# A change to a kernel

A Trainium2 kernel in raw Bass. Each change is traced through the code before it is run; then its result is given, and at the end why.

## The inputs

From the reference program:

~~~python
kernel_name = 'mk_flamingo_gated_d1_seqx_r8_d154a9'
~~~

The reference program's inputs, by name, type and shape:

~~~text
x: float32 [8, 128, 512]
ctx_4096: float32 [8, 128, 512]
mask_1x1xSxS2_bk0: bool [1, 1, 128, 128]
g_xattn: float32 [1]
g_ffn: float32 [1]
L0_xattn_Wq: float32 [512, 4096]
L0_xattn_Wk: float32 [512, 1024]
L0_xattn_Wv: float32 [512, 1024]
L0_xattn_Wo: float32 [4096, 512]
L0_ffn_gate_qweight: int32 [64, 1376]
L0_ffn_gate_scales: float16 [4, 1376]
L0_ffn_gate_zeros: int32 [4, 172]
L0_ffn_up_qweight: int32 [64, 1376]
L0_ffn_up_scales: float16 [4, 1376]
L0_ffn_up_zeros: int32 [4, 172]
L0_ffn_down_qweight: int32 [172, 512]
L0_ffn_down_scales: float16 [11, 512]
L0_ffn_down_zeros: int32 [11, 64]
~~~

## The kernel

This version passes the check below. Parts that the changes do not touch are left out, as marked.

~~~python
from contextlib import ExitStack
import numpy as np
import concourse.bass as bass
from concourse import mybir
ALU = mybir.AluOpType
ACT = mybir.ActivationFunctionType
F32 = mybir.dt.float32
F32R = mybir.dt.float32r
F16 = mybir.dt.float16
U32 = mybir.dt.uint32
U8 = mybir.dt.uint8
AX_X = mybir.AxisListType.X
P = 128
B = 8
T = 128
C = 512
# ... lines 17 to 20 left out
GC = HG * D
# ... lines 22 to 25 left out
PACK = 8
WORDS = C // PACK
HALF = B // 2
ATTN_MULT = 0.08838834764831845
# ... lines 30 to 37 stand in the diff
TAIL = SLOTS - B
AHEAD = HALF
SHIFT = TAIL + 2
def wait(eng, s, n):
    if not isinstance(n, int) or n > 0:
        eng.wait_ge(s, n)
# ... lines 44 to 47 left out
def flamingo_block(nc, x, ctx_in, mask, g_xattn, g_ffn, Wq, Wk, Wv, Wo,
                   gate_q, gate_s, gate_z, up_q, up_s, up_z, down_q, down_s, down_z,
                   cos_sin_t, nibble, out):
    with ExitStack() as here:
        at = [SBUF_BASE]
        def over(name, shape, dt, offset):
            return nc.alloc_sbuf_tensor_at(name, shape, dt, offset=offset)
        def sb(name, shape, dt):
            offset = at[0]
            at[0] += (int(np.prod(shape[1:])) * BYTES[dt] + 31) // 32 * 32
            return over(name, shape, dt, offset)
        def ps(name, shape):
            return here.enter_context(nc.psum_tensor(name, shape, F32))
        def sem(name):
            return here.enter_context(nc.semaphore(name))
        acc = sb("acc", [P, B, C], F32)
        xT_hi = sb("xT_hi", [P, KT, B, T], F32R)
        xT_lo = sb("xT_lo", [P, KT, B, T], F32R)
        def split_buffers(name, shape):
            hi = sb(f"{name}_hi", shape, F32R)
            raw = over(f"{name}_raw", shape, F32, at[0])
# ... lines 69 to 71 left out
        wq_hi, wq_lo, wq_raw = zip(*[split_buffers(f"wq{h}", [P, KT, D]) for h in range(HG)])
# ... lines 73 to 76 left out
        wo_at = [at[0]]
        wo_0 = split_buffers("wo0", [P, HG, C])
        cT_hi_at = at[0]
        cT_hi, cT_lo, cT_raw = split_buffers("cT", [P, KT, B, T])
# ... lines 81 to 84 left out
        r_tot = sb("r_tot", [P, GC], F32)
        wo_at.append(at[0])
        wo_1 = split_buffers("wo1", [P, HG, C])
        wo_hi, wo_lo, wo_raw = zip(wo_0, wo_1)
        kT_hi = sb("kT_hi", [P, 2, HALF, T], F32R)
        kT_lo = sb("kT_lo", [P, 2, HALF, T], F32R)
# ... lines 91 to 95 left out
        qT_hi, qT_lo = zip(*[(sb(f"qT_hi{half}", [P, HALF, HG, T], F32R), sb(f"qT_lo{half}", [P, HALF, HG, T], F32R))
                             for half in range(2)])
        q_sin = sb("q_sin", [P, HALF * T], F32)
        k_sin = sb("k_sin", [P, HALF * T], F32)
        share = sb("share", [P, C], F32)
        stats = sb("stats", [P, B, 6], F32)
# ... lines 102 to 107 stand in the diff
        table_load = sb("table_load", [P, 1], F32)
        nib = sb("nib", [P, 1 + PACK], U32)
        k_tab = sb("k_tab", [P, 2, T], F32)
        q_tab = sb("q_tab", [P, 2, T], F32)
        mask_bytes = sb("mask_bytes", [P, T // 4], U32)
        mask_f = sb("mask_f", [P, T], F32)
        keep = mask_f
        keepT = sb("keepT", [P, T], F32)
        seen = sb("seen", [P, 1], F32)
        live = sb("live", [P, 1], F32)
        dead = sb("dead", [P, 1], F32)
        fold = sb("fold", [P, P], F32)
        partial = sb("partial", [P, GC // 32], F32)
        r_small = sb("r_small", [P, GC // 32], F32)
        live_rows = over("live_rows", [P, T], F32, wo_at[1])
# ... lines 123 to 129 stand in the diff
        scales = over("scales", [P, 2, 2, C], F16, wq_at + 6 * C * 4)
        zeros = over("zeros", [P, 2, 3 * C], U8, wk_at)
        gate_s16 = over("gate_s16", [P, NT, KT], F16, wk_at + 6 * C)
        gate_s32 = over("gate_s32", [P, 2, KT], F32, wk_at + 6 * C + 128)
        w_full = over("w_full", [P, 2, 2, C], F32, wv_at)
        gate_int = over("gate_int", [P, 2, KT, P], F32R, wo_at[0])
        up_hi = over("up_hi", [P, 2, KT, P], F32R, wo_at[0] + 2 * C * 4)
        up_lo = over("up_lo", [P, 2, KT, P], F32R, wo_at[0] + 4 * C * 4)
        first_sum = over("first_sum", [P, 2, C], F32, wo_at[0] + 6 * C * 4)
        wd_hi = over("wd_hi", [P, NT * C], F32R, cT_hi_at)
        wd_lo = over("wd_lo", [P, NT * C], F32R, cT_hi_at + NT * C * 4)
        later_sum = over("later_sum", [P, 2, C], F32, q_at)
        gate_sum = over("gate_sum", [P, 2, C], F32, q_at + 2 * C * 4)
        xn2t = over("xn2t", [P, 2, C], F32, q_at + 4 * C * 4)
        silu = over("silu", [P, 2, C], F32, q_at + 8 * C * 4)
        inner = over("inner", [P, 2, C], F32, q_at + 10 * C * 4)
        h_hi = over("h_hi", [P, 2, C], F32R, q_at + 12 * C * 4)
        h_lo = over("h_lo", [P, 2, C], F32R, q_at + 14 * C * 4)
        y16 = over("y16", [P, 2, C], F16, wq_at)
        kept_hi = over("kept_hi", [P, NT * C], F32R, wo_at[1])
        kept_lo = over("kept_lo", [P, NT * C], F32R, wo_at[1] + NT * C * 4)
# ... lines 151 to 160 left out
        x_banks = [ps_o[:], ps_pv[:], ps_tot[:]]
# ... lines 162 to 165 left out
        def by_seq(bank):
            return bank.rearrange("p (b t) -> p b t", b=HALF)
        def by_k(bank):
            return bank.rearrange("p (k t) -> p k t", k=KT)
        def four(tensor, k, half):
            return tensor[:, k, half * HALF:(half + 1) * HALF, :].rearrange("p b t -> p (b t)")
# ... lines 172 to 174 left out
        ld_wq = [sem(f"ld_wq{h}") for h in range(HG)]
        ld_wv0 = [sem("ld_wv0_a"), sem("ld_wv0_b")]
        ld_wk, ld_wv = sem("ld_wk"), sem("ld_wv")
        ld_wo = [sem(f"ld_wo{par}") for par in range(2)]
# ... lines 179 to 184 stand in the diff
        wq_rounded, wq_split = sem("wq_rounded"), sem("wq_split")
        wk_rounded, wk_split = sem("wk_rounded"), sem("wk_split")
        wv_rounded, wv_split = sem("wv_rounded"), sem("wv_split")
        wo_rounded, wo_split = sem("wo_rounded"), sem("wo_split")
# ... lines 189 to 196 left out
        p_turned, p_summed, r_spread, fold_done = sem("p_turned"), sem("p_summed"), sem("r_spread"), sem("fold_done")
# ... lines 198 to 222 left out
        def parts_of(s):
# ... lines 224 to 226 left out
            parts = {0: [("wo", g, 3)], 1: [("wv", (g + 1) // 2, 0), ("wv", (g + 1) // 2, 1)] if g % 2 else [],
                     2: [("wq", g + 1, 0)], 3: [("wq", g + 1, 1)], 4: [("wq", g + 1, 2), ("wk", g + 1, 0)],
# ... lines 229 to 251 left out
        with nc.Block() as block:
            @block.sync
            def _(sp):
                def load_wq(g, h):
                    if g > 0:
                        sp.wait_ge(q_done, (g - 1) * B + HALF + h + 1)
                    n = g * HG + h
                    sp.dma_start(wq_raw[h][:], wq_v[:, :, n * D:(n + 1) * D]).then_inc(ld_wq[h], 16)
                def load_wk(g):
                    wait(sp, k_done, 2 * g)
                    sp.dma_start(wk_raw[:], wk_v[:, :, g * D:(g + 1) * D]).then_inc(ld_wk, 16)
                def load_wv(p):
                    wait(sp, v_done, p * B)
                    sp.dma_start(wv_raw[:], wv_v[:, :, 2 * p * D:2 * (p + 1) * D]).then_inc(ld_wv, 16)
                def load_wo(g):
                    wait(sp, o_done, (g - 1) * B)
                    sp.dma_start(wo_raw[g % 2][:], wo_v[:, g * HG:(g + 1) * HG, :]).then_inc(ld_wo[g % 2], 16)
                def load_ctx(b):
                    sp.dma_start(cT_raw[:, :, b, :], ctx_in[b]).then_inc(ld_ctx[b], 16)
                def load_x(b):
                    sp.dma_start(acc[:, b, :], x[b]).then_inc(ld_x[b], 16)
                def store_zeros():
                    sp.wait_ge(zero_step, 3)
                    for i in range(2):
                        sp.dma_start(zero_dram[i].rearrange("(a g) (j w) -> (g j) a w", a=2, w=4 * PACK),
                                     zero_bytes[0:ZERO_ROWS, i, :].rearrange("p (a w) -> p a w", a=2)).then_inc(zero_stored, 16)
                    sp.dma_start(zero_dram_down.rearrange("m (j w) -> (m j) w", w=PACK * PACK),
                                 zero_bytes[0:ZERO_ROWS_DOWN, 2, :]).then_inc(zero_stored, 16)
                load_x(0)
                sp.dma_start(mask_bytes[:], mask).then_inc(ld_mask, 16)
                load_x(1)
                for i in range(2):
                    ks = slice(2 * i, 2 * i + 2)
                    sp.dma_start(wv_raw[:, ks, :], wv_v[:, ks, 0:2 * D]).then_inc(ld_wv0[i], 16)
# ... lines 286 to 290 left out
                sp.dma_start(k_tab[:], cos_sin_t).then_inc(ld_tab, 16)
# ... lines 292 to 303 left out
                sp.dma_start(gates[:, 0:1], g_xattn.unsqueeze(0).to_broadcast([P, 1])).then_inc(ld_gates, 16)
                sp.dma_start(gates[:, 1:2], g_ffn.unsqueeze(0).to_broadcast([P, 1])).then_inc(ld_gates, 16)
# ... lines 306 to 308 left out
                sp.dma_start(nib[:], nibble).then_inc(ld_nib, 16)
                sp.wait_ge(words_clear, 1)
                for i, z in enumerate((gate_z, up_z)):
                    sp.dma_start(zero_words[0:ZERO_ROWS, i, :].rearrange("p (a w) -> p a w", a=2),
                                 z.rearrange("(a g) (j w) -> (g j) a w", a=2, w=4)).then_inc(ld_words, 16)
                sp.dma_start(zero_words[0:ZERO_ROWS_DOWN, 2, :], down_z.rearrange("m (j w) -> (m j) w", w=PACK)).then_inc(ld_words, 16)
                load_wo(1)
                for g in range(1, KV):
                    load_wq(g, 0)
                    load_wq(g, 1)
                    if g == 1:
                        store_zeros()
                    else:
# ... lines 322 to 327 left out
                def load_q(pair, n):
# ... lines 329 to 331 left out
                    wait(sp, scaled, m - 1)
                    for i, q in enumerate((gate_q, up_q)):
                        for k in range(KT):
                            src = q[k * 16:(k + 1) * 16, bass.ds(m * P, cols)].unsqueeze(1).to_broadcast([16, PACK, cols])
                            sp.dma_start(packed[par][:, i, k * P:k * P + cols], src).then_inc(ld_q[par], 16)
                    src = down_q[bass.ds(m * 16, rows // PACK), :].unsqueeze(1).to_broadcast([rows // PACK, PACK, C])
                    sp.dma_start(packed[par][0:rows, 2, :], src).then_inc(ld_q[par], 16)
                def load_zs(pair, n):
# ... lines 340 to 342 left out
                    for i in range(2):
                        src = zero_dram[i][:, bass.ds(m * P, cols)].unsqueeze(0).to_broadcast([P, KT, cols])
                        sp.dma_start(zeros[:, par, i * C:(i + 1) * C].rearrange("p (k c) -> p k c", k=KT)[:, :, 0:cols],
                                     src).then_inc(ld_zs[par], 16)
                    src = up_s[:, bass.ds(m * P, cols)].unsqueeze(0).to_broadcast([P, KT, cols])
                    sp.dma_start(scales[:, par, 0, :].rearrange("p (k c) -> p k c", k=KT)[:, :, 0:cols],
                                 src).then_inc(ld_zs[par], 16)
                    sp.dma_start(zeros[:, par, 2 * C:3 * C],
                                 zero_dram_down[bass.ds(m, 1), :].to_broadcast([P, C])).then_inc(ld_zs[par], 16)
                    sp.dma_start(scales[:, par, 1, :],
                                 down_s[bass.ds(m, 1), :].to_broadcast([P, C])).then_inc(ld_zs[par], 16)
                sp.wait_ge(q_done, SLOTS - 2)
                load_q(0, 0)
                sp.wait_ge(q_done, SLOTS - 1)
                load_q(0, 1)
                sp.wait_ge(k_done, 2 * KV)
                sp.dma_start(gate_s16[:], gate_s).then_inc(ld_gate_s, 16)
                sp.wait_ge(q_done, SLOTS)
                sp.wait_ge(zero_stored, 48)
                load_zs(0, 0)
                load_zs(0, 1)
                with sp.Fori(1, 5) as i:
# ... lines 365 to 369 left out
                for b in range(B):
                    sp.wait_ge(sum_done, b + 1)
                    sp.dma_start(out[b], acc[:, b, :]).then_inc(stored, 16)
                sp.wait_ge(stored, 16 * B)
            @block.gpsimd
            def _(pool):
                nc.gpsimd.memset(ident[:], 0.0).then_inc(id_zero, 1)
                nc.gpsimd.memset(minus_half[:], -0.5).then_inc(half_done, 1)
                pool.wait_ge(id_zero, 1)
# ... lines 379 to 384 stand in the diff
                    n = bs.stop - bs.start
                    pool.wait_ge(var_done, part + 1)
                    nc.gpsimd.tensor_tensor(rstd[:, bs, :], rstd[:, bs, :], minus_half[:].unsqueeze(1).to_broadcast([P, n, 1]),
                                            ALU.pow).then_inc(rstd_done, 1)
                def ctx_rest(b):
                    pool.wait_ge(ctx_hi[b], 1)
                    nc.gpsimd.tensor_tensor(cT_lo[:, :, b, :], cT_raw[:, :, b, :], cT_hi[:, :, b, :].bitcast(F32),
                                            ALU.subtract).then_inc(ctx_lo[b], 1)
                def split_w(kind, g, part):
                    if kind == "wq":
                        pool.wait_ge(wq_rounded, g * HG + part + 1)
                        nc.gpsimd.tensor_tensor(wq_lo[part][:], wq_raw[part][:], wq_hi[part][:].bitcast(F32),
                                                ALU.subtract).then_inc(wq_split, 1)
                    elif kind == "wk":
                        pool.wait_ge(wk_rounded, g + 1)
                        nc.gpsimd.tensor_tensor(wk_lo[:], wk_raw[:], wk_hi[:].bitcast(F32),
                                                ALU.subtract).then_inc(wk_split, 1)
                    elif kind == "wv":
                        ks = slice(2 * part, 2 * part + 2)
                        pool.wait_ge(wv_rounded, 2 * g + part + 1)
                        nc.gpsimd.tensor_tensor(wv_lo[:, ks, :], wv_raw[:, ks, :], wv_hi[:, ks, :].bitcast(F32),
                                                ALU.subtract).then_inc(wv_split, 1)
                    else:
                        par = g % 2
                        pool.wait_ge(wo_rounded, g * HG + part + 1)
                        nc.gpsimd.tensor_tensor(wo_lo[par][:, part, :], wo_raw[par][:, part, :],
                                                wo_hi[par][:, part, :].bitcast(F32), ALU.subtract).then_inc(wo_split, 1)
                def apply_mask(s):
# ... lines 413 to 416 left out
                    nc.gpsimd.tensor_tensor(pr, pr, keepT[:].unsqueeze(1).to_broadcast([P, HG, T]),
                                            ALU.mult).then_inc(masked, 1)
                def sin_q(n):
# ... lines 420 to 422 left out
                    nc.gpsimd.tensor_tensor(by_seq(q_sin[:]), by_seq(q_sin[:]), q_tab[:, 1, :].unsqueeze(1).to_broadcast([P, HALF, T]),
                                            ALU.mult).then_inc(q_sined, 1)
                def sin_k(kj):
# ... lines 426 to 428 left out
                    nc.gpsimd.tensor_tensor(by_seq(k_sin[:]), by_seq(k_sin[:]), k_tab[:, 1, :].unsqueeze(1).to_broadcast([P, HALF, T]),
                                            ALU.mult).then_inc(k_sined, 1)
                invert_std(0)
                split_w("wv", 0, 0)
                split_w("wv", 0, 1)
# ... lines 434 to 444 stand in the diff
                split_w("wq", 0, 3)
                sin_q(2)
                sin_q(3)
                def invert_std2(b):
                    pool.wait_ge(var2, b + 1)
                    nc.gpsimd.tensor_tensor(rstd[:, b, :], rstd[:, b, :], minus_half[:], ALU.pow).then_inc(rstd2, 1)
                def scale(pair, n):
                    m, par = pair * 2 + n, n % 2
                    wait(pool, centred, m + 1)
                    nc.gpsimd.tensor_tensor(w_full[:, par], w_full[:, par], scales[:, par, :, :], ALU.mult).then_inc(scaled, 1)
# ... lines 455 to 475 left out
                def add_share(s):
                    b = s % B
                    pool.wait_ge(share_scaled, s - TAIL + 1)
                    nc.gpsimd.tensor_tensor(acc[:, b, :], acc[:, b, :], share[:], ALU.add).then_inc(acc_done, 1)
# ... lines 480 to 517 left out
            def _(act):
                def round_w(kind, g, part):
                    if kind == "wq":
                        act.wait_ge(ld_wq[part], (g + 1) * 16)
                        if g > 0:
                            act.wait_ge(q_done, (g - 1) * B + HALF + part + 1)
                        nc.scalar.copy(wq_hi[part][:], wq_raw[part][:]).then_inc(wq_rounded, 1)
                    elif kind == "wk":
                        act.wait_ge(ld_wk, (g + 1) * 16)
                        wait(act, k_done, 2 * g)
                        nc.scalar.copy(wk_hi[:], wk_raw[:]).then_inc(wk_rounded, 1)
                    elif kind == "wv":
                        ks = slice(2 * part, 2 * part + 2)
                        if g == 0:
                            act.wait_ge(ld_wv0[part], 16)
                        else:
                            act.wait_ge(ld_wv, g * 16)
                            act.wait_ge(v_done, g * B)
                        nc.scalar.copy(wv_hi[:, ks, :], wv_raw[:, ks, :]).then_inc(wv_rounded, 1)
                    else:
                        par = g % 2
                        if g == 1 and part == 0:
                            act.wait_ge(zero_stored, 48)
                            act.wait_ge(tab_done, 2)
                        act.wait_ge(ld_wo[par], (g // 2 + 1) * 16)
                        wait(act, o_done, (g - 1) * B)
                        nc.scalar.copy(wo_hi[par][:, part, :], wo_raw[par][:, part, :]).then_inc(wo_rounded, 1)
                def prep_x(b):
                    act.wait_ge(x_T, b + 1)
                    nc.scalar.copy(xT_hi[:, :, b, :], by_k(x_banks[b % 3])).then_inc(x_hi, 1)
                def prep_ctx(b):
                    act.wait_ge(ld_ctx[b], 16)
                    nc.scalar.copy(cT_hi[:, :, b, :], cT_raw[:, :, b, :]).then_inc(ctx_hi[b], 1)
                def turn_q(n):
                    act.wait_ge(q_done, n + 1)
                    wait(act, q_roped, n)
                    nc.scalar.copy(q_sin[0:D // 2], q_banks[n % 2][D // 2:D])
                    nc.scalar.copy(q_sin[D // 2:D], q_banks[n % 2][0:D // 2]).then_inc(q_turned, 1)
                def round_q(n):
                    g, half, h = q_job(n)
                    act.wait_ge(q_roped, n + 1)
                    wait(act, s_done, n // HALF * HALF - HALF)
                    nc.scalar.copy(qT_hi[half][:, :, h, :], by_seq(q_banks[n % 2])).then_inc(q_rounded, 1)
                def turn_k(kj):
                    act.wait_ge(k_done, kj + 1)
                    wait(act, k_roped, kj)
                    nc.scalar.copy(k_sin[0:D // 2], bank_kv[D // 2:D])
                    nc.scalar.copy(k_sin[D // 2:D], bank_kv[0:D // 2]).then_inc(k_turned, 1)
                def round_k(kj):
                    act.wait_ge(k_roped, kj + 1)
                    wait(act, s_done, (kj - 1) * HALF)
                    nc.scalar.copy(kT_hi[:, kj % 2, :, :], by_seq(bank_kv[:])).then_inc(k_rounded, 1)
                def round_v(v):
                    act.wait_ge(v_done, v + 1)
# ... lines 572 to 577 stand in the diff
                prep_x(0)
                prep_x(1)
# ... lines 580 to 610 stand in the diff
                    wait(act, odd_scaled, 4 * (m - 1))
                    nc.scalar.copy(gate_s32[:, par, :], gate_s16[:, bass.ds(m, 1), :].rearrange("p m k -> p (m k)")
                                   ).then_inc(gate_s_done, 1)
                    wait(act, scaled, m + 1)
                    wait(act, up_done, 2 * (m - 1))
                    nc.scalar.copy(up_hi[:, par].rearrange("p k c -> p (k c)"), w_full[:, par, 0, :])
                    nc.scalar.copy(wd_hi[:, bass.ds(m * C, C)], w_full[:, par, 1, :]).then_inc(w_rounded, 1)
                def scale_even(pair, n, half, k):
# ... lines 619 to 623 left out
                    nc.scalar.activation(first_sum[0:rows, k // 2, :], ps_g[0][0:rows, :], ACT.Copy,
                                         scale=gate_s32[0:rows, n % 2, k:k + 1]).then_inc(even_scaled, 1)
                def norm2_hi(b):
                    act.wait_ge(prep2_T, b + 1)
                    nc.scalar.copy(xT_hi[:, :, b, :], by_k(norm2_banks[b])).then_inc(prep2_hi, 1)
                def round_p(s):
                    act.wait_ge(masked, s + 1)
                    wait(act, pv_done, s)
                    nc.scalar.copy(p_hi[:], probs[:, s % 2, :]).then_inc(p_rounded, 1)
                def round_a(s):
                    act.wait_ge(norm_done, s + 1)
                    wait(act, o_done, s)
                    nc.scalar.copy(aT_hi[:], attn[:]).then_inc(a_rounded, 1)
                def cap_and_exp(s):
                    act.wait_ge(s_done, s + 1)
                    nc.scalar.activation(ps_s[:], ps_s[:], ACT.Tanh, scale=ATTN_MULT / MAX_ATTN).then_inc(tanh_done, 1)
# ... lines 640 to 642 left out
                    nc.scalar.activation(probs[:, s % 2, :], ps_s[:], ACT.Exp,
                                         scale=MAX_ATTN).then_inc(exp_done, 1)
                def scale_share(s):
                    act.wait_ge(o_done, s + 1)
                    act.wait_ge(acc_done, s)
                    nc.scalar.activation(share[:], ps_o[:], ACT.Copy, scale=tgates[:, 0:1]).then_inc(share_scaled, 1)
                def slot(s):
# ... lines 650 to 652 left out
                        round_a(s - 2)
                    if runs(s - 1) and s <= TAIL:
                        round_p(s - 1)
                    if TAIL <= s - 3 < SLOTS - 1:
# ... lines 657 to 665 stand in the diff
                        turn_q(n)
                    for v in v_of(s):
                        round_v(v)
                    for kj in k_of(s):
# ... lines 670 to 690 left out
                def round_inner(pair, n, half):
# ... lines 692 to 699 left out
                    nc.scalar.copy(dst, inner[0:rows, half, :]).then_inc(inner_rounded, 1)
# ... lines 701 to 730 left out
                for b in range(B):
                    act.wait_ge(down_done, b + 1)
                    wait(act, sum_done, b - 1)
                    nc.scalar.copy(y16[:, b % 2, :], ps_d[b % 4][:]).then_inc(y_done, 1)
            @block.vector
            def _(dve):
                def norm_moments(b):
                    dve.wait_ge(ld_x[b], 16)
                    nc.vector.bn_stats(stats[:, b, :], acc[:, b, :]).then_inc(stats_done, 1)
                    dve.wait_ge(stats_done, b + 1)
                    nc.vector.bn_aggr(moments[:, b, :], stats[:, b, :]).then_inc(moments_done, 1)
                def norm_var(part):
# ... lines 743 to 752 stand in the diff
                    nc.vector.tensor_tensor(xT_lo[:, :, b, :], by_k(x_banks[b % 3]), xT_hi[:, :, b, :].bitcast(F32),
                                            ALU.subtract).then_inc(x_lo, 1)
                def ctx_rest(b):
                    dve.wait_ge(ctx_hi[b], 1)
                    nc.vector.tensor_tensor(cT_lo[:, :, b, :], cT_raw[:, :, b, :], cT_hi[:, :, b, :].bitcast(F32),
                                            ALU.subtract).then_inc(ctx_lo[b], 1)
                def cos_q(n):
                    dve.wait_ge(q_turned, n + 1)
                    nc.vector.tensor_tensor(by_seq(q_banks[n % 2]), by_seq(q_banks[n % 2]),
                                            q_tab[:, 0, :].unsqueeze(1).to_broadcast([P, HALF, T]),
                                            ALU.mult).then_inc(q_cosed, 1)
# ... lines 764 to 772 left out
                def cos_k(kj):
                    dve.wait_ge(k_turned, kj + 1)
                    nc.vector.tensor_tensor(by_seq(bank_kv[:]), by_seq(bank_kv[:]),
                                            k_tab[:, 0, :].unsqueeze(1).to_broadcast([P, HALF, T]),
                                            ALU.mult).then_inc(k_cosed, 1)
# ... lines 778 to 785 left out
                def v_rest(v):
                    dve.wait_ge(v_rounded, v + 1)
                    nc.vector.tensor_tensor(v_lo[:, v % B, :, :].rearrange("p h d -> p (h d)"), v_bank,
                                            v_hi[:, v % B, :, :].rearrange("p h d -> p (h d)").bitcast(F32),
                                            ALU.subtract).then_inc(v_split, 1)
                norm_moments(0)
                norm_moments(1)
                norm_var(0)
                dve.wait_ge(ld_mask, 16)
                nc.vector.tensor_copy(mask_f[:], mask_bytes[:].bitcast(U8)).then_inc(mask_step, 1)
                norm_apply(0)
                norm_apply(1)
                ctx_rest(0)
                norm_moments(2)
                norm_moments(3)
                norm_var(1)
                x_rest(0)
                x_rest(1)
                dve.wait_ge(mask_step, 1)
                nc.vector.reduce_sum(seen[:], mask_f[:], AX_X).then_inc(mask_step, 1)
                norm_apply(2)
                norm_apply(3)
                dve.wait_ge(mask_step, 2)
                nc.vector.tensor_scalar(live[:], seen[:], 1.0, None, ALU.min).then_inc(mask_step, 1)
# ... lines 810 to 825 stand in the diff
                nc.vector.tensor_tensor(q_tab[:], k_tab[:], ps_s[:, T:2 * T].unsqueeze(1).to_broadcast([P, 2, T]),
# ... lines 827 to 859 stand in the diff
                    m, par = pair * 2 + n, n % 2
                    q = packed[par][:].rearrange("p i c -> p (i c)")
                    if 0 in parts:
# ... lines 863 to 876 left out
                def unpack_zeros():
                    dve.wait_ge(ld_nib, 16)
                    dve.wait_ge(ld_words, 48)
                    nc.vector.tensor_tensor(zero_nibs[:], zero_words[:].rearrange("p i w -> p (i w)").unsqueeze(2).to_broadcast([P, 3 * PACK, PACK]),
                                            nib[:, 1:1 + PACK].unsqueeze(1).to_broadcast([P, 3 * PACK, PACK]),
# ... lines 882 to 887 left out
                def scale_odd(pair, n, half, k):
# ... lines 889 to 893 left out
                    nc.vector.scalar_tensor_tensor(out=later_sum[0:rows, k // 2, :], in0=ps_g[1][0:rows, :],
                                                   scalar=gate_s32[0:rows, n % 2, k:k + 1],
                                                   in1=first_sum[0:rows, k // 2, :], op0=ALU.mult,
                                                   op1=ALU.add).then_inc(odd_scaled, 1)
                def moments2_of(b):
                    dve.wait_ge(acc_done, TAIL + b + 1)
                    nc.vector.bn_stats(stats[:, b, :], acc[:, b, :]).then_inc(stats2, 1)
                    dve.wait_ge(stats2, b + 1)
                    nc.vector.bn_aggr(moments[:, b, :], stats[:, b, :]).then_inc(moments2, 1)
                    dve.wait_ge(moments2, b + 1)
                    nc.vector.tensor_scalar(rstd[:, b, :], moments[:, b, 1:2], EPS, None, ALU.add).then_inc(var2, 1)
                def norm2_apply(b):
                    dve.wait_ge(rstd2, b + 1)
                    wait(dve, prep2_T, b - 1)
                    nc.vector.tensor_scalar(xn2t[:, b % 2, :], acc[:, b, :], moments[:, b, 0:1], rstd[:, b, :],
                                            ALU.subtract, ALU.mult).then_inc(xn2, 1)
# ... lines 910 to 913 left out
                def sum_p(s):
                    dve.wait_ge(masked, s + 1)
                    wait(dve, norm_done, s)
                    nc.vector.transpose(r_tot[:], probs[:, s % 2, :]).then_inc(p_turned, 1)
                    dve.wait_ge(p_turned, s + 1)
                    wait(dve, tot_done, s)
                    nc.vector.reduce_sum(partial[:], r_tot[:].rearrange("p (c e) -> p c e", e=32), AX_X).then_inc(p_summed, 1)
# ... lines 921 to 924 left out
                def normalise(s):
# ... lines 926 to 929 left out
                    nc.vector.transpose(r_tot[:].rearrange("p (c e) -> p c e", e=32),
                                        r_small[:].unsqueeze(2).to_broadcast([P, GC // 32, 32])).then_inc(r_spread, 1)
# ... lines 932 to 934 left out
                    nc.vector.tensor_tensor(attn[:], ps_pv[:], r_tot[:], ALU.mult).then_inc(norm_done, 1)
                def add_o(s):
                    dve.wait_ge(o_done, s + 1)
                    wait(dve, acc_done, s)
                    nc.vector.scalar_tensor_tensor(out=acc[:, s % B, :], in0=ps_o[:], scalar=tgates[:, 0:1],
                                                   in1=acc[:, s % B, :], op0=ALU.mult,
                                                   op1=ALU.add).then_inc(acc_done, 1)
                def slot(s):
# ... lines 943 to 950 left out
                    if TAIL + 5 <= s < TAIL + 9:
                        norm2_lo(s - TAIL - 5)
                    if s == TAIL + 9:
# ... lines 954 to 962 stand in the diff
                        cos_q(n)
                    for v in v_of(s):
                        v_rest(v)
# ... lines 966 to 1002 left out
                def make_inner(pair, n, half):
# ... lines 1004 to 1008 left out
                    nc.vector.tensor_tensor(inner[0:rows, half, :], ps_u[half][0:rows, :], silu[0:rows, half, :],
                                            ALU.mult).then_inc(inner_done, 1)
# ... lines 1011 to 1049 left out
                for b in range(B):
                    dve.wait_ge(y_done, b + 1)
                    nc.vector.scalar_tensor_tensor(out=acc[:, b, :], in0=y16[:, b % 2, :], scalar=tgates[:, 1:2],
                                                   in1=acc[:, b, :], op0=ALU.mult, op1=ALU.add).then_inc(sum_done, 1)
            @block.tensor
# ... lines 1055 to 1064 stand in the diff
                    pe.wait_ge(wq_split, g * HG + h + 1)
                    if h == 0 and g == 0:
                        pe.wait_ge(x_lo, (half + 1) * HALF)
                    wait(pe, q_split, n - 1)
                    for k in range(KT):
                        mm = split_matmul(nc, q_banks[n % 2], wq_hi[h][:, k, :], wq_lo[h][:, k, :],
                                          four(xT_hi, k, half), four(xT_lo, k, half), k == 0, k == KT - 1)
                    mm.then_inc(q_done, 1)
                def make_k(kj):
                    g, half = kj // 2, kj % 2
                    pe.wait_ge(wk_split, g + 1)
                    if g == 0:
                        for b in range(half * HALF, (half + 1) * HALF):
                            pe.wait_ge(ctx_lo[b], 1)
                    wait(pe, k_split, kj)
                    for k in range(KT):
                        mm = split_matmul(nc, bank_kv[:], wk_hi[:, k, :], wk_lo[:, k, :],
                                          four(cT_hi, k, half), four(cT_lo, k, half), k == 0, k == KT - 1)
                    mm.then_inc(k_done, 1)
                def make_v(v):
                    p, b = v // B, v % B
                    pe.wait_ge(wv_split, 2 * (p + 1))
                    if p == 0:
                        pe.wait_ge(ctx_lo[b], 1)
                    wait(pe, v_split, v)
                    for k in range(KT):
                        mm = split_matmul(nc, v_bank, cT_hi[:, k, b, :], cT_lo[:, k, b, :],
                                          wv_hi[:, k, :], wv_lo[:, k, :], k == 0, k == KT - 1)
                    mm.then_inc(v_done, 1)
                def score(s):
                    half, b = s // HALF % 2, s % HALF
                    pe.wait_ge(q_split, s // HALF * HALF + HALF)
                    pe.wait_ge(k_split, s // HALF + 1)
                    wait(pe, exp_done, s)
                    split_matmul(nc, ps_s[:], kT_hi[:, half, b, :], kT_lo[:, half, b, :],
                                 qT_hi[half][:, b, :, :].rearrange("p h t -> p (h t)"),
                                 qT_lo[half][:, b, :, :].rearrange("p h t -> p (h t)"), True, True).then_inc(s_done, 1)
# ... lines 1102 to 1108 stand in the diff
                    pe.wait_ge(p_summed, s + 1)
                    nc.tensor.matmul(ps_tot[:, 0:GC // 32], fold[:], partial[:], start=True, stop=True).then_inc(tot_done, 1)
                    split_matmul(nc, ps_pv[:], v_hi[:, b, g % 2, :], v_lo[:, b, g % 2, :], p_hi[:], p_lo[:],
                                 True, True).then_inc(pv_done, 1)
                def project(s):
# ... lines 1114 to 1118 left out
                    for h in range(HG):
                        mm = split_matmul(nc, ps_o[:], aT_hi[:, h * T:(h + 1) * T], aT_lo[:, h * T:(h + 1) * T],
                                          wo_hi[wp][:, h, :], wo_lo[wp][:, h, :], h == 0, h == HG - 1)
                    mm.then_inc(o_done, 1)
                def gate_up(pair, n, half, groups=range(KT)):
                    m, par = pair * 2 + n, n % 2
                    cols = LAST if isinstance(pair, int) and n == NT - 1 else P
                    for k in groups:
# ... lines 1127 to 1133 left out
                        mm = split_matmul(nc, ps_u[half][0:cols, :], up_hi[:, par, k, 0:cols], up_lo[:, par, k, 0:cols],
                                          four(xT_hi, k, half), four(xT_lo, k, half), k == 0, k == KT - 1)
                        if k == KT - 1:
                            mm.then_inc(up_done, 1)
# ... lines 1138 to 1142 left out
                def norm2_T(b):
                    pe.wait_ge(xn2, b + 1)
                    if b < B - 2:
                        wait(pe, prep2_lo, b - 1 if b < HALF + 1 else b)
                    for i in range(KT):
                        mm = nc.tensor.transpose(norm2_banks[b][:, i * T:(i + 1) * T], xn2t[:, b % 2, i * P:(i + 1) * P], ident[:])
                    mm.then_inc(prep2_T, 1)
                def down_first(pair, n, start):
# ... lines 1151 to 1154 left out
                    for b in range(HALF):
                        mm = split_matmul(nc, ps_d[b][:], h_hi[0:rows, par, b * T:(b + 1) * T],
                                          h_lo[0:rows, par, b * T:(b + 1) * T],
                                          wd_hi[0:rows, bass.ds(m * C, C)], wd_lo[0:rows, bass.ds(m * C, C)], start, last)
                        if last:
                            mm.then_inc(down_done, 1)
                    return mm
                prep(0)
                prep(1)
                make_v(0)
                prep(2)
# ... lines 1166 to 1179 stand in the diff
                make_q(3)
                def slot(s):
                    for n in q_of(s):
                        make_q(n)
                    for v in v_of(s):
                        make_v(v)
# ... lines 1186 to 1193 left out
                    if s == TAIL + 8:
                        pe.wait_ge(gate_centred, 1)
                        pe.wait_ge(w_split, 1)
                        pe.wait_ge(prep2_lo, HALF)
# ... lines 1198 to 1220 left out
                for b in range(HALF, B):
                    pe.wait_ge(inner_split, 2 * NT)
                    pe.wait_ge(y_done, b - HALF + 1)
                    for n in range(NT):
                        rows = LAST if n == NT - 1 else P
                        at = n * C + (b - HALF) * T
                        mm = split_matmul(nc, ps_d[b % 4][:], kept_hi[0:rows, at:at + T], kept_lo[0:rows, at:at + T],
                                          wd_hi[0:rows, n * C:(n + 1) * C], wd_lo[0:rows, n * C:(n + 1) * C],
                                          n == 0, n == NT - 1)
                    mm.then_inc(down_done, 1)
# ... lines 1231 to 1274 left out
~~~

## The check

Each version is built for the chip and then run in the instruction-level simulator with its race detector on. The run must end, and the outputs must be finite and agree with the reference within bounds. A version can fail by a data race, a semaphore race, a deadlock, NaN or inf, wrong values, a read of memory that it has not written, or a refusal by the build. The simulator fills memory that was never written with NaN and refuses most reads of bytes that still belong to an earlier tile.

## Change 1, to the kernel above

~~~diff
--- before.py
+++ after.py
@@ -30,8 +30,8 @@
 MAX_ATTN = 30.0
 EPS = 1e-5
 BYTES = {F32: 4, F32R: 4, U32: 4, F16: 2}
-V_AT = (-5, -4, -1, 0, 1, 3, 5, 7)
-NORM_PARTS = (slice(0, 2), slice(2, HALF), slice(HALF, B))
+V_AT = (-5, -4, -2, -1, 0, 3, 5, 7)
+NORM_PARTS = (slice(0, 2), slice(2, 4), slice(4, 6), slice(6, 8))
 ZERO_ROWS = 86
 ZERO_ROWS_DOWN = 88
 SBUF_BASE = 384
@@ -102,6 +102,7 @@
         moments = sb("moments", [P, B, 2], F32)
         rstd = sb("rstd", [P, B, 1], F32)
         minus_half = sb("minus_half", [P, 1], F32)
+        minus_mean = sb("minus_mean", [P, B, 1], F32)
         ident = sb("ident", [P, P], F32)
         gates = sb("gates", [P, 2], F32)
         tgates = sb("tgates", [P, 2], F32)
@@ -123,7 +124,7 @@
         zero_words = over("zero_words", [P, 3, PACK], U32, wo_at[1] + 2048)
         zero_nibs = over("zero_nibs", [P, 3 * PACK, PACK], U32, wo_at[1] + 2048 + 128)
         zero_bytes = over("zero_bytes", [P, 3, PACK * PACK], U8, wo_at[1] + 2048 + 1024)
-        xn = over("xn", [P, 2, C], F32, wo_at[1] + 4096)
+        xn = over("xn", [P, HALF, C], F32, wo_at[1] + 4096)
         zero_dram = [nc.dram_tensor(f"zero_dram{i}", (KT, INTER), U8).ap() for i in range(2)]
         zero_dram_down = nc.dram_tensor("zero_dram_down", (NT, C), U8).ap()
         packed = [over(f"packed{i}", [P, 3, C], U32, wq_at + i * 3 * C * 4) for i in range(2)]
@@ -179,6 +180,8 @@
         id_zero, id_done, half_done = sem("id_zero"), sem("id_done"), sem("half_done")
         stats_done, moments_done, var_done = sem("stats_done"), sem("moments_done"), sem("var_done")
         rstd_done, xn_done = sem("rstd_done"), sem("xn_done")
+        mean_done, x_centred, xn_late = sem("mean_done"), sem("x_centred"), sem("xn_late")
+        rows_done, keep_done = sem("rows_done"), sem("keep_done")
         x_T, x_hi, x_lo = sem("x_T"), sem("x_hi"), sem("x_lo")
         ctx_hi, ctx_lo = [sem(f"ctx_hi{b}") for b in range(B)], [sem(f"ctx_lo{b}") for b in range(B)]
         mask_step, keep_T, tab_done, tg_done = sem("mask_step"), sem("keep_T"), sem("tab_done"), sem("tg_done")
@@ -379,6 +382,12 @@
                 nc.gpsimd.affine_select(out=ident[:], in_=ident[:], compare_op=ALU.not_equal, fill=1.0,
                                         base=0, pattern=[[-1, P]], channel_multiplier=1).then_inc(id_done, 1)
                 nc.gpsimd.memset(zero_words[:], 0).then_inc(words_clear, 1)
+                nc.gpsimd.memset(fold[:], 0.0).then_inc(fold_done, 1)
+                for j in range(4):
+                    pool.wait_ge(fold_done, j + 1)
+                    nc.gpsimd.affine_select(out=fold[:].rearrange("p (i c) -> p i c", i=4), in_=fold[:].rearrange("p (i c) -> p i c", i=4),
+                                            compare_op=ALU.not_equal, fill=1.0, base=-32 * j, pattern=[[0, 4], [-1, 32]],
+                                            channel_multiplier=1).then_inc(fold_done, 1)
                 pool.wait_ge(half_done, 1)
                 def invert_std(part):
                     bs = NORM_PARTS[part]
@@ -434,11 +443,14 @@
                 invert_std(1)
                 split_w("wq", 0, 0)
                 ctx_rest(1)
+                pool.wait_ge(mask_step, 4)
+                nc.gpsimd.tensor_scalar(keep[:], mask_f[:], dead[:], None, ALU.max).then_inc(keep_done, 1)
+                split_w("wq", 0, 1)
                 split_w("wk", 0, 0)
-                split_w("wq", 0, 1)
+                invert_std(2)
                 ctx_rest(3)
                 sin_q(0)
-                invert_std(2)
+                invert_std(3)
                 split_w("wq", 0, 2)
                 sin_q(1)
                 sin_k(0)
@@ -572,6 +584,16 @@
                     if v >= B:
                         act.wait_ge(pv_done, (2 * (v // B) - 1) * B + v % B + 1)
                     nc.scalar.copy(v_hi[:, v % B, :, :].rearrange("p h d -> p (h d)"), v_bank).then_inc(v_rounded, 1)
+                def centre_x(b):
+                    act.wait_ge(mean_done, 1)
+                    act.wait_ge(x_T, b - HALF + 1)
+                    nc.scalar.activation(xn[:, b % HALF, :], acc[:, b, :], ACT.Identity,
+                                         bias=minus_mean[:, b, :]).then_inc(x_centred, 1)
+                def scale_x(b):
+                    act.wait_ge(rstd_done, 4)
+                    act.wait_ge(x_centred, b - HALF - 1)
+                    nc.scalar.activation(xn[:, b % HALF, :], xn[:, b % HALF, :], ACT.Copy,
+                                         scale=rstd[:, b, :]).then_inc(xn_late, 1)
                 round_w("wv", 0, 0)
                 round_w("wv", 0, 1)
                 prep_ctx(0)
@@ -580,31 +602,40 @@
                 prep_ctx(1)
                 round_v(0)
                 round_w("wq", 0, 0)
+                act.wait_ge(mask_step, 3)
+                nc.scalar.copy(live_rows[:], live[:].to_broadcast([P, T])).then_inc(rows_done, 1)
                 prep_x(2)
                 prep_x(3)
+                round_w("wq", 0, 1)
+                prep_ctx(2)
                 round_w("wk", 0, 0)
-                prep_ctx(2)
-                round_w("wq", 0, 1)
+                prep_ctx(3)
                 round_v(1)
-                prep_ctx(3)
                 turn_q(0)
+                centre_x(6)
+                round_v(2)
                 round_w("wq", 0, 2)
-                round_v(2)
+                scale_x(6)
+                centre_x(7)
                 round_q(0)
                 turn_q(1)
+                prep_x(4)
+                scale_x(7)
+                round_w("wq", 0, 3)
+                prep_x(5)
                 turn_k(0)
-                round_w("wq", 0, 3)
                 round_q(1)
+                round_v(3)
+                turn_q(2)
                 round_k(0)
-                turn_q(2)
-                prep_x(4)
-                prep_x(5)
+                prep_x(6)
+                prep_x(7)
                 act.wait_ge(ld_gates, 32)
                 nc.scalar.activation(tgates[:], gates[:], ACT.Tanh).then_inc(tg_done, 1)
                 round_q(2)
                 turn_q(3)
-                prep_x(6)
-                prep_x(7)
+                prep_ctx(4)
+                prep_ctx(5)
                 round_q(3)
                 def round_ffn(pair, n):
                     m, par = pair * 2 + n, n % 2
@@ -657,9 +688,9 @@
                         scale_share(s - 3)
                     for kind, g, part in parts_of(s):
                         round_w(kind, g, part)
-                    if s < 2:
-                        prep_ctx(HALF + 2 * s)
-                        prep_ctx(HALF + 2 * s + 1)
+                    if s == 0:
+                        prep_ctx(6)
+                        prep_ctx(7)
                     for kj in k_of(s - 1):
                         round_k(kj)
                     for n in q_of(s):
@@ -743,10 +774,12 @@
                     bs = NORM_PARTS[part]
                     dve.wait_ge(moments_done, bs.stop)
                     nc.vector.tensor_scalar(rstd[:, bs, :], moments[:, bs, 1:2], EPS, None, ALU.add).then_inc(var_done, 1)
+                def norm_mean():
+                    bs = NORM_PARTS[3]
+                    nc.vector.tensor_scalar(minus_mean[:, bs, :], moments[:, bs, 0:1], -1.0, None, ALU.mult).then_inc(mean_done, 1)
                 def norm_apply(b):
-                    dve.wait_ge(rstd_done, b // 2 + 1 if b < HALF else 3)
-                    wait(dve, x_T, b - 1)
-                    nc.vector.tensor_scalar(xn[:, b % 2, :], acc[:, b, :], moments[:, b, 0:1], rstd[:, b, :],
+                    dve.wait_ge(rstd_done, b // 2 + 1)
+                    nc.vector.tensor_scalar(xn[:, b % HALF, :], acc[:, b, :], moments[:, b, 0:1], rstd[:, b, :],
                                             ALU.subtract, ALU.mult).then_inc(xn_done, 1)
                 def x_rest(b):
                     dve.wait_ge(x_hi, b + 1)
@@ -810,16 +843,18 @@
                 v_rest(0)
                 dve.wait_ge(mask_step, 3)
                 nc.vector.tensor_scalar(dead[:], live[:], -1.0, 1.0, ALU.mult, ALU.add).then_inc(mask_step, 1)
-                nc.vector.tensor_copy(live_rows[:], live[:].to_broadcast([P, T])).then_inc(mask_step, 1)
                 x_rest(2)
-                dve.wait_ge(mask_step, 5)
-                nc.vector.tensor_scalar(keep[:], mask_f[:], dead[:], None, ALU.max).then_inc(mask_step, 1)
                 x_rest(3)
                 ctx_rest(2)
                 v_rest(1)
-                for b in range(HALF, B):
-                    norm_moments(b)
+                norm_moments(4)
+                norm_moments(5)
                 norm_var(2)
+                norm_moments(6)
+                norm_moments(7)
+                norm_apply(4)
+                norm_var(3)
+                norm_mean()
                 dve.wait_ge(keep_T, 1)
                 nc.vector.tensor_copy(keepT[:], ps_s[:, 0:T]).then_inc(tab_done, 1)
                 dve.wait_ge(ld_tab, 16)
@@ -827,33 +862,28 @@
                                         ALU.mult).then_inc(tab_done, 1)
                 dve.wait_ge(tab_done, 2)
                 cos_q(0)
+                norm_apply(5)
                 v_rest(2)
                 add_q(0)
-                norm_apply(4)
                 cos_q(1)
                 q_rest(0)
+                x_rest(4)
                 cos_k(0)
                 add_q(1)
+                x_rest(5)
                 add_k(0)
-                norm_apply(5)
                 q_rest(1)
+                v_rest(3)
                 cos_q(2)
                 k_rest(0)
-                x_rest(4)
-                x_rest(5)
+                x_rest(6)
                 add_q(2)
-                norm_apply(6)
-                norm_apply(7)
+                x_rest(7)
                 q_rest(2)
                 cos_q(3)
-                x_rest(6)
-                x_rest(7)
+                ctx_rest(4)
+                ctx_rest(5)
                 add_q(3)
-                dve.wait_ge(id_done, 1)
-                nc.vector.reduce_sum(r_tot[:, 0:32], ident[:].rearrange("p (i c) -> p c i", i=4), AX_X).then_inc(fold_done, 1)
-                dve.wait_ge(fold_done, 1)
-                nc.vector.tensor_copy(fold[:].rearrange("p (i c) -> p i c", i=4),
-                                      r_tot[:, 0:32].unsqueeze(1).to_broadcast([P, 4, 32])).then_inc(fold_done, 1)
                 q_rest(3)
                 dve.wait_ge(tg_done, 1)
                 def unpack(pair, n, parts=range(2)):
@@ -954,9 +984,9 @@
                         scale_odd(0, 0, 0, 3)
                     if runs(s - 1) and s - 1 < SHIFT:
                         p_rest(s - 1)
-                    if s < 2:
-                        ctx_rest(HALF + 2 * s)
-                        ctx_rest(HALF + 2 * s + 1)
+                    if s == 0:
+                        ctx_rest(6)
+                        ctx_rest(7)
                     if runs(s - 3) and s - 3 < TAIL:
                         add_o(s - 3)
                     for n in q_of(s):
@@ -1055,10 +1085,13 @@
             def _(pe):
                 pe.wait_ge(id_done, 1)
                 def prep(b):
-                    pe.wait_ge(xn_done, b + 1)
+                    if b < HALF + 2:
+                        pe.wait_ge(xn_done, b + 1)
+                    else:
+                        pe.wait_ge(xn_late, b - HALF - 1)
                     wait(pe, x_lo, b - 2)
                     for i in range(KT):
-                        mm = nc.tensor.transpose(x_banks[b % 3][:, i * T:(i + 1) * T], xn[:, b % 2, i * P:(i + 1) * P], ident[:])
+                        mm = nc.tensor.transpose(x_banks[b % 3][:, i * T:(i + 1) * T], xn[:, b % HALF, i * P:(i + 1) * P], ident[:])
                     mm.then_inc(x_T, 1)
                 def make_q(n):
                     g, half, h = q_job(n)
@@ -1102,7 +1135,7 @@
                 def weigh(s):
                     g, b = s // B, s % B
                     if s == 0:
-                        pe.wait_ge(fold_done, 2)
+                        pe.wait_ge(fold_done, 5)
                     pe.wait_ge(v_split, g // 2 * B + b + 1)
                     pe.wait_ge(p_split, s + 1)
                     wait(pe, norm_done, s)
@@ -1166,14 +1199,16 @@
                 prep(3)
                 make_v(1)
                 make_q(0)
-                pe.wait_ge(mask_step, 6)
+                pe.wait_ge(rows_done, 1)
+                pe.wait_ge(keep_done, 1)
                 nc.tensor.transpose(ps_s[:, T:2 * T], live_rows[:], ident[:])
                 nc.tensor.transpose(ps_s[:, 0:T], keep[:], ident[:]).then_inc(keep_T, 1)
                 make_v(2)
                 make_q(1)
+                prep(4)
                 make_k(0)
-                prep(4)
                 prep(5)
+                make_v(3)
                 make_q(2)
                 prep(6)
                 prep(7)
~~~

### Trace

1. The diff in order.
- `V_AT`: v=2, 3 and 4 move to slots -2, -1 and 0. `NORM_PARTS` becomes four pairs.
- New `minus_mean` [P,8,1], 32 bytes per partition.
- `xn` goes from [P,2,C] to [P,HALF,C], still at `wo_at[1] + 4096`.
- New semaphores `mean_done`, `x_centred`, `xn_late`, `rows_done`, `keep_done`.
- Pool: builds `fold` with a memset and four selects, computes `keep`, and has a fourth `invert_std`.
- ACT: `centre_x`/`scale_x` for b=6,7, `live_rows`, a reordered prologue, and context 4 and 5 moved before the slots.
- DVE: `norm_mean`; `norm_apply` loses its `x_T` wait and indexes `b % HALF`; `keep`, `live_rows` and `fold` are removed; the order changes.
- PE: `prep` waits on `xn_done` or `xn_late`; `weigh` waits `fold_done` 5; `rows_done`/`keep_done` replace `mask_step` 6; the prologue is reordered.

2. `fold`. The memset gives `fold_done` 1 and the selects j=0..3 give 2..5, each behind `pool.wait_ge(fold_done, j + 1)`. Select j sets 1.0 where p - 32j - c = 0 for all four i. That is the old sum of identity blocks repeated four times. `weigh(0)` waits for 5, the final count.

3. Mask chain. `mask_step` goes 1 (copy), 2 (sum), 3 (`live`), 4 (`dead`). ACT reads `live` after 3. Pool reads `dead` and `mask_f` after 4 and writes in place, since `keep = mask_f`. The DVE sum that reads `mask_f` is increment 2, so it is finished. PE waits for both results, and all operands are in SBUF, which Pool may access.

4. Mean and rstd. `norm_mean` has no wait of its own, but `norm_var(3)` just before it on DVE waits `moments_done` 8. `centre_x(6)` waits `mean_done` 1. `scale_x(6)` waits `rstd_done` 4 and `x_centred` 6-4-1 = 1, and b=7 needs 2. `prep(6)` needs `xn_late` 1 and `prep(7)` needs 2. (x - mean)·rstd is unchanged numerically.

5. Does `norm_apply` without its `x_T` wait overwrite a live slot? b=4 writes slot 0, whose reader is `prep(0)`. DVE ran `x_rest(0)` earlier, which waited `x_hi` 1, and that follows `x_T` 1. b=5 writes slot 1, covered likewise by `x_rest(1)`. `centre_x(6)` waits `x_T` 3 and `centre_x(7)` waits 4, so slots 2 and 3 are free of their PE readers.

6. Could the new order deadlock? ACT `scale_x(6)` needs `rstd_done` 4. Pool reaches `invert_std(3)` after `sin_q(0)`, which needs `turn_q(0)`, earlier on ACT. `round_v(2)` needs PE `make_v(2)`, which comes after the mask transposes and needs `v_rest(1)`, earlier on DVE than its `keep_T` wait. `prep_x(4)` needs `prep(4)`, which needs `norm_apply(4)` and `rstd_done` 3; Pool reaches that after `split_w("wk",0,0)`, whose rounding comes earlier on ACT. `turn_k(0)` needs `make_k(0)`, before `prep(5)` on PE. `prep_x(6)` needs `make_q(2)`, hence `q_split` 1 from `q_rest(0)`. No cycle appears among the printed lines.

7. What lies under the larger `xn`? `C` is 512 and `T` and `P` are 128. The attention tiles agree with HG·D = 512, so HG = 4. `wo1_hi` is [P,4,512] F32R, 8192 bytes, at `wo_at[1]`. The line `raw = over(f"{name}_raw", shape, F32, at[0])` runs after `hi` is taken, so `wo_raw[1]` covers `wo_at[1]` + 8192 to + 16384.
The old `xn` took 2·2048 = 4096 bytes, + 4096 to + 8192, ending exactly where the raw half begins. The new one takes 4·2048 = 8192 bytes, + 4096 to + 12288. Slot 2 (+ 8192 to + 10240) is `wo_raw[1][:, 0, :]` and slot 3 (+ 10240 to + 12288) is `wo_raw[1][:, 1, :]`.

8. Who writes `wo_raw[1]`, and when? SP calls `load_wo(1)` after the zero-word loads. Inside, `wait(sp, o_done, (g - 1) * B)` is `wait(sp, o_done, 0)`, which emits nothing. The last printed SP wait before it is `sp.wait_ge(words_clear, 1)`, met by an early Pool memset of `zero_words`. The first later wait, in `load_wq(1, 0)`, comes after this DMA. The diff does not touch the SP block. SP lines 286 to 290, 292 to 303 and 306 to 308 are left out; the old layout gave them no reason to wait on `xn`, because the raw half held nothing else.

9. Is there an order from the other side? `norm_apply(2)` and `norm_apply(3)` on DVE wait only `rstd_done` 2. `centre_x(6)` and `centre_x(7)` wait `mean_done` and `x_T`. `prep(2)`, `prep(3)`, `prep(6)` and `prep(7)` wait for `xn_done`/`xn_late` and `x_lo`. None waits on `ld_wo[1]`. The g=1 guards in `round_w` (`zero_stored` 48, `tab_done` 2) hold only the ACT copy into `wo_hi[1]`, not the DMA into `wo_raw[1]`. The Trainium skill's DMA page says the ordering available is the completion semaphore, so queue position does not help.

10. Consequence: the DMA write of 8192 bytes is concurrent with DVE and ACT writes and PE reads of `xn` slots 2 and 3. Landing early, heads 0 and 1 of group 1's output weights are overwritten with normalised rows; landing late, x rows are overwritten. The accesses conflict without an order whatever the timing.

11. Remaining places. The small overlays end below + 4096 (`zero_bytes` at + 3072 plus 192), so `xn` does not reach them. ctx 4 and 5 are rounded and split before slot 0, where `make_v(4)` runs. `minus_mean` adds 32 bytes; the total cannot be formed from the printed lines.

12. Weighing: semaphore counts, numerics and queue orders hold. The one fault is the grown `xn` over `wo_raw[1]` against an ungated `load_wo(1)`. Wrong values would follow, but the race detector should meet the unordered pair first. The forecast is a data race, with the unseen SP lines as the remaining doubt.

Verdict before the run: it fails with a data race (chance of passing: 7 in 100).

### Result

The version failed with a data race.

~~~text
RaceCondition: Single-core race (core 0)
WRITE(wo1_raw_82) without proper synchronization with prior op READ(xn_122) which is PE instruction #21, but this WRITE is only synchronized with PE instructions through #0. The current op is SDMA packets on HWDGE queue of SP (qSPDynamicHW) engines 0,1,2,3,4,5,6,7,8,9,10,11,12,13,14,15 (#32 on engine 0).
Prior Instruction I-5745 :  PE Matmult wait:S[xn_done]>=3 out=[dt.float32@ps_tot_set:[[512, 128], [1, 128]]] in=[dt.float32@ident_102_set:[[128, 128], [1, 128]], dt.float32@xn_122_set+1024:[[2048, 128], [1, 128]]] start_tensor_calc=True stop_tensor_calc=True is_transpose=True tile_size=(128, 128) tile_position=(0, 0) 
Current Instruction I-182 :  SP DMACopy out=[dt.float32@wo1_raw_82_set:[[2048, 128], [512, 4], [1, 512]]] in=[dt.float32@in_Wo_set+262144:[[512, 128], [65536, 4], [1, 512]]] queue=qSPDynamicHW mode=Copy oob_is_err=True cce_op=AluOpType.bypass single_packet=False ant_dge_precooked=True  update:S[ld_wo1]+=16
~~~

## Trying a fix

Steps 7 to 10 found this fault: wo1_raw is written by the SP DMA on ld_wo1 while the PE transpose behind xn_done>=3 reads xn at +1024, slot 2. The load must wait for x_T 8, after the last readers, prep(6) and prep(7).

~~~diff
--- before.py
+++ after.py
@@ -316,4 +316,5 @@
                                  z.rearrange("(a g) (j w) -> (g j) a w", a=2, w=4)).then_inc(ld_words, 16)
                 sp.dma_start(zero_words[0:ZERO_ROWS_DOWN, 2, :], down_z.rearrange("m (j w) -> (m j) w", w=PACK)).then_inc(ld_words, 16)
+                sp.wait_ge(x_T, 8)
                 load_wo(1)
                 for g in range(1, KV):
~~~

x_T 8 follows all eight prep calls, and each follows its DVE or ACT write of xn, so the DMA comes after every access to slots 2 and 3. The new risk is a deadlock, but the next SP wait, q_done 5 in load_wq(1, 0), already lies behind prep(7) on PE. The space total and a fault hidden in left-out lines remain as doubts; passing is likely. Chance of passing: 87 in 100.

The patched version passed the check.

The passing run confirms that waiting for `x_T` 8 closes the race and lets no second fault show; the patched version was not run on a chip. The patch cures the fault. The count is not too high, since slot 3's last reader is `prep(7)`. It gives up the overlap of the group 1 `wo` load with the `prep` transposes. Giving `xn` bytes outside `wo_raw[1]` is another place to mend.

## Why change 1 failed

The deciding rule is that conflicting accesses to shared bytes, by a DMA and an engine, must be ordered; it comes from the code and the message, and the Trainium skill's DMA page makes the completion semaphore the ordering a kernel author has. Before the change, the protection was one of layout: the two-slot `xn` ended exactly where the raw half begins. On a chip (not run) the values could come out wrong: x rows or the group 1 output weights could be overwritten.

The trace in hindsight. The forecast was right. Steps 7 and 8 decided it. One small slip is in step 9, "`prep(2)`, `prep(3)`, `prep(6)` and `prep(7)` wait for `xn_done`/`xn_late` and `x_lo`": for b=2 the `x_lo` count is 0, so `prep(2)` waits on `xn_done` alone, as the message prints. Step 8 also says that the raw half "held nothing else": `kept_hi`, [P, NT*C] at `wo_at[1]`, lies over it too, but it belongs to the later feed-forward part, so the forecast does not change. Steps 7 and 8 rested partly on left-out lines: HG = 4 was inferred, and some SP lines were unseen. The result settles both, since the DMA writes 4 rows of 512 and is ordered only through PE #0. The patched version passed, which agrees with step 12 that this was the one fault.

To carry over. When a buffer overlaid at a fixed offset grows, compute its new end against every tensor in that region, and check that every conflicting access to the newly covered bytes, by a DMA or an engine, is ordered before or after the grown buffer's own reads and writes there. A wait helper called with a count of 0 gives no order.
